# A change to a kernel

A Trainium2 kernel in raw Bass. Each change is traced through the code before it is run; then its result is given, and at the end why.

## The inputs

From the reference program:

~~~python
kernel_name = 'mk_hybrid_d1_jaxref_r8_079c1e'
~~~

The reference program's inputs, by name, type and shape:

~~~text
L0_attn_a_x: float32 [16, 512, 128]
L0_attn_a_norm_w: float32 [128]
L0_attn_a_in_proj_w: float32 [512, 128]
L0_attn_a_conv_w: float32 [256, 4]
L0_attn_a_conv_b: float32 [256]
L0_attn_a_x_proj_w: float32 [40, 256]
L0_attn_a_dt_w: float32 [256, 8]
L0_attn_a_dt_b: float32 [256]
L0_attn_a_A_log: float32 [256, 16]
L0_attn_a_Dp: float32 [256]
L0_attn_a_out_proj_w: float32 [128, 256]
L0_attn_a_ff_w1: float32 [128, 128]
L0_attn_a_ff_b1: float32 [128]
L0_attn_a_ff_w2: float32 [128, 128]
L0_attn_a_ff_b2: float32 [128]
L0_attn_a_ff_ln_w: float32 [128]
L0_attn_a_ff_ln_b: float32 [128]
L0_attn_b_W_in: float32 [128, 128]
L0_attn_b_b_in: float32 [128]
L0_attn_b_B_mat: float32 [128, 16]
L0_attn_b_C_mat: float32 [16, 128]
L0_attn_b_W_B: float32 [128, 128]
L0_attn_b_b_B: float32 [128]
L0_attn_b_W_D: float32 [128, 128]
L0_attn_b_b_D: float32 [128]
L0_attn_b_W_out: float32 [128, 128]
L0_attn_b_b_out: float32 [128]
L0_attn_b_W_ig: float32 [128, 16]
L0_attn_b_b_ig: float32 [16]
L0_attn_b_W_fg: float32 [128, 16]
L0_attn_b_b_fg: float32 [16]
L0_attn_b_gamma: float32 [128]
L0_attn_b_beta: float32 [128]
L0_ffn_w_q: float32 [128, 1024]
L0_ffn_keys: float32 [8, 32, 2, 64]
L0_ffn_w_down: float32 [8192, 128]
L0_ffn_w_up: float32 [8192, 128]
~~~

## The kernel

This version passes the check below. Parts that the changes do not touch are left out, as marked.

~~~python
from contextlib import ExitStack
import concourse.bass as bass
from concourse import mybir
ALU = mybir.AluOpType
ACT = mybir.ActivationFunctionType
F32 = mybir.dt.float32
BF16 = mybir.dt.bfloat16
I32 = mybir.dt.int32
U32 = mybir.dt.uint32
AX_X = mybir.AxisListType.X
P = 128
NB, T = 16, 512
NT = T // P
DI = 256
NH = DI // P
NS = 16
NK = 4
DR = 8
HEADS, KEYS, DK = 8, 32, 64
GR = 2 * HEADS
SIM = GR * KEYS
EPS = 1e-5
EXP_AND_LN = "natural_log_exp_and_others"
GELU_AND_TANH = "gelu_and_others"
SILU = "silu_and_others"
SIGMOID = "sigmoid_and_others"
BC = 2 * NS
PART = (0, 64, 96)
DT0 = 32
IG, FG, BX = 0, 32, 64
NDA = 4
NBC = 3
NP = 4
NCR = 1
BUFFER = [n % NP for n in range(NS)]
HALF = NT // 2
SPREAD = [(0, 0)] + [x for n in range(NS) for x in ((0, n + 1), (1, n)) if x[1] < NS]
LEAD = 3
PRE, CORE, POST = "pre", "core", "post"
OFFSET = {PRE: 1, CORE: 0, POST: -1}
DEPTH = 4
LAST_ITERATION = NB - 1 + DEPTH
LOOP_FROM, LOOP_TO = 5, 15
TURN = 4 * NS
TAPS_SLOT = 5
SLOTS = {
# ... lines 47 to 52 left out
    "pe_out": (POST, (0,)),
    "pe_ff1": (POST, (0,)),
    "pe_ff2": (POST, (5,)),
    "pe_ln_a": (POST, (10,)),
    "pe_turn_e1": (POST, (24,)),
    "pe_sim_e1": (POST, (30, 35, 43, 45)),
    "pe_flip_e1": (POST, (40, 49)),
    "pe_code_e1": (POST, (40, 50)),
    "pe_sum_e1": (POST, (89, 97)),
    "pe_turn_b": (POST, (118,)),
    "pe_xp": (POST, (118,)),
    "pe_gate": (POST, (119,)),
    "pe_y": (POST, (125,)),
    "pe_z": (POST, (138,)),
    "pe_ln_c": (POST, (139,)),
    "pe_turn_e2": (POST, (174,)),
    "pe_sim_e2": (POST, (175, 177, 182, 183)),
    "pe_flip_e2": (POST, (179, 185)),
    "pe_code_e2": (POST, (181, 190)),
    "pe_sum_e2": (POST, (245, 247)),
    "act_rstd_x": (PRE, (0,)),
    "act_rms_x": (PRE, (3,)),
    "act_keep_x": (PRE, (37,)),
    "act_norm_x": (PRE, (8,)),
# ... lines 77 to 85 left out
    "act_out": (POST, (1,)),
    "act_gelu": (POST, (7,)),
    "act_rstd_a": (POST, (8,)),
    "act_rstd_e1": (POST, (18,)),
    "act_norm_e1": (POST, (23,)),
    "act_turn_e1": (POST, (25,)),
    "act_flip_e1": (POST, (43, 49)),
    "act_gelu_e1": (POST, (74, 78)),
    "act_scale_e1": (POST, (76, 85, 87, 92)),
    "act_out_e1": (POST, (92, 101)),
    "act_rstd_b": (POST, (109,)),
    "act_norm_b": (POST, (112,)),
    "act_turn_b": (POST, (123,)),
    "act_xp": (POST, (124,)),
    "act_gate": (POST, (126,)),
    "act_tanh": (POST, (138,)),
    "act_rstd_c": (POST, (139,)),
    "act_rstd_e2": (POST, (157,)),
    "act_norm_e2": (POST, (173,)),
    "act_turn_e2": (POST, (175,)),
    "act_flip_e2": (POST, (180, 190)),
    "act_gelu_e2": (POST, (230, 240)),
    "act_scale_e2": (POST, (243, 246, 246, 247)),
    "act_out_e2": (POST, (250, 252)),
    "dve_stats_x": (PRE, (0,)),
    "dve_square_x": (PRE, (5,)),
    "dve_shift_x": (PRE, (9,)),
# ... lines 113 to 129 left out
    "pool_delta": (PRE, (63,)),
    "pool_x1": (POST, (11,)),
    "pool_x3": (POST, (140,)),
    "pool_fetch_e1": (POST, (56, 58, 63, 66)),
    "pool_fetch_e2": (POST, (205, 222, 223, 234)),
    "sp_xres": (POST, (26,)),
    "sp_store": (POST, (220,)),
}
LAST_SLOTS = {
    "pe_out": (POST, (0,)),
    "pe_ff1": (POST, (0,)),
    "pe_ff2": (POST, (0,)),
    "pe_ln_a": (POST, (9,)),
    "pe_turn_e1": (POST, (22,)),
    "pe_sim_e1": (POST, (22, 25, 31, 36)),
    "pe_flip_e1": (POST, (25, 42)),
    "pe_code_e1": (POST, (26, 48)),
    "pe_sum_e1": (POST, (83, 90)),
    "pe_turn_b": (POST, (116,)),
    "pe_xp": (POST, (121,)),
    "pe_gate": (POST, (124,)),
    "pe_y": (POST, (124,)),
    "pe_z": (POST, (144,)),
    "pe_ln_c": (POST, (147,)),
    "pe_turn_e2": (POST, (173,)),
    "pe_sim_e2": (POST, (175, 179, 182, 186)),
    "pe_flip_e2": (POST, (179, 189)),
    "pe_code_e2": (POST, (181, 190)),
    "pe_sum_e2": (POST, (248, 254)),
    "act_out": (POST, (0,)),
    "act_gelu": (POST, (0,)),
    "act_rstd_a": (POST, (3,)),
    "act_rstd_e1": (POST, (11,)),
    "act_norm_e1": (POST, (23,)),
    "act_turn_e1": (POST, (23,)),
    "act_flip_e1": (POST, (33, 47)),
    "act_gelu_e1": (POST, (76, 79)),
    "act_scale_e1": (POST, (82, 86, 89, 96)),
    "act_out_e1": (POST, (97, 102)),
    "act_rstd_b": (POST, (111,)),
    "act_norm_b": (POST, (113,)),
    "act_turn_b": (POST, (122,)),
    "act_xp": (POST, (124,)),
    "act_gate": (POST, (125,)),
    "act_tanh": (POST, (128,)),
    "act_rstd_c": (POST, (144,)),
    "act_rstd_e2": (POST, (151,)),
    "act_norm_e2": (POST, (169,)),
    "act_turn_e2": (POST, (172,)),
    "act_flip_e2": (POST, (184, 189)),
    "act_gelu_e2": (POST, (218, 250)),
    "act_scale_e2": (POST, (230, 248, 251, 251)),
    "act_out_e2": (POST, (253, 255)),
    "dve_x1": (POST, (6,)),
    "dve_stats_e1": (POST, (10,)),
    "dve_shift_e1": (POST, (20,)),
# ... lines 186 to 204 left out
POOL_STATES = (1, 9, 11)
DVE_STATES = tuple(n for n in range(NS) if n not in POOL_STATES)
def offset(phase, slot):
    return OFFSET[phase] - slot // TURN
def due(stage, i, q, slot):
    phase, slots = SLOTS[stage]
    last = isinstance(i, int) and i >= NB and stage in LAST_SLOTS
    for k, own in enumerate(slots):
        new = LAST_SLOTS[stage][1][k] if last else own
        both = last and i == NB and new // TURN < own // TURN
        for x in (own, new) if both else (new,):
            o = offset(phase, x)
            assert -DEPTH <= o <= OFFSET[phase] and new // TURN <= own // TURN
            if x % TURN == slot and (not isinstance(i, int) or 0 <= i + o < NB):
                yield i + o, (q + o) % 2, k
def at(b, per, k=0):
    return b * per + (k + 1)
def later(b):
    return not (isinstance(b, int) and b == 0)
def second(b):
    return not (isinstance(b, int) and b < 2)
def phases(i):
    return {p for p, o in OFFSET.items() if p != POST and 0 <= i + o < NB}
def run_pipeline(eng, iteration):
    iteration(-1, 1, phases(-1))
    for i in range(LOOP_FROM):
        iteration(i, i % 2, phases(i))
    every = {PRE, CORE}
    with eng.Fori(LOOP_FROM, LOOP_TO - 1, 2) as i:
        iteration(i, LOOP_FROM % 2, every)
        iteration(i + 1, 1 - LOOP_FROM % 2, every)
    for i in range(LOOP_TO, LAST_ITERATION + 1):
        iteration(i, i % 2, phases(i))
def build(nc, A):
    with ExitStack() as ctx:
        def sb(name, shape, dt=F32):
            return ctx.enter_context(nc.sbuf_tensor(name, shape, dt))
        def sem(name):
            return ctx.enter_context(nc.semaphore(name))
# ... lines 244 to 262 left out
        ident16 = sb("ident16", [P, P], BF16)
# ... lines 264 to 306 left out
        class Experts:
            def __init__(self, n):
# ... lines 309 to 327 left out
                self.normed = sem(f"e{n}_normed")
                self.turned = sem(f"e{n}_turned")
                self.turned_sb = sem(f"e{n}_turned_sb")
                self.sim = sem(f"e{n}_sim")
                self.topped = sem(f"e{n}_topped")
                self.masked = sem(f"e{n}_masked")
                self.flipped = sem(f"e{n}_flipped")
                self.flipped_sb = sem(f"e{n}_flipped_sb")
                self.coded = sem(f"e{n}_coded")
                self.picks = sem(f"e{n}_picks")
                self.indexed = sem(f"e{n}_indexed")
                self.opened = sem(f"e{n}_opened")
                self.fetched = [sem(f"e{n}_fetched{t}") for t in range(NT)]
                self.dotted = sem(f"e{n}_dotted")
# ... lines 342 to 346 left out
        e1, e2 = Experts(1), Experts(2)
        bcast = [ctx.enter_context(nc.psum_tensor(f"bcast{k}", [P, 1, T], F32)) for k in range(NBC)]
        ysum = ctx.enter_context(nc.psum_tensor("ysum", [P, NH, T], F32))
        bank = [ctx.enter_context(nc.psum_tensor(f"bank{k}", [P, T], F32)) for k in range(3)]
# ... lines 351 to 442 left out
        def everywhere(row):
            return row.partition_broadcast(P)
# ... lines 445 to 464 left out
        FIRST = len(first_loads) + len(first_padded)
        LOADS = len(loads)
        with nc.Block() as setup:
            @setup.sync
            def _(sp):
                sp.dma_start(x_in[:], A["x"][0]).then_inc(x_loaded, 16)
                for dst, src in first_loads[1::2]:
                    sp.dma_start(dst, src).then_inc(first_in, 16)
                sp.wait_ge(cleared, 1)
                for dst, src in first_padded[1::2]:
                    sp.dma_start(dst, src).then_inc(first_in, 16)
            @setup.gpsimd
            def _(pool):
                pool.memset(ident[:], 0.0).then_inc(made, 1)
                pool.wait_ge(made, 1)
                pool.affine_select(out=ident[:], in_=ident[:], compare_op=ALU.not_equal, fill=1.0, base=0,
                                   pattern=[[-1, P]], channel_multiplier=1).then_inc(made, 1)
                pool.iota(powers_i, pattern=[[2 * KEYS, P // KEYS]], base=127 + 2 * KEYS - 2,
                          channel_multiplier=-2).then_inc(made, 1)
                pool.wait_ge(made, 3)
                pool.tensor_scalar(out=powers_i, in0=powers_i, scalar1=0.0, scalar2=254.0, op0=ALU.max,
                                   op1=ALU.min).then_inc(made, 1)
                pool.wait_ge(made, 4)
                pool.tensor_scalar(out=powers_i, in0=powers_i, scalar1=float(1 << 23), scalar2=None,
                                   op0=ALU.mult).then_inc(made, 1)
                pool.wait_ge(made, 5)
                pool.affine_select(out=powers_f, in_=powers_f, compare_op=ALU.is_ge, fill=0.0, base=0,
                                   pattern=[[-KEYS, P // KEYS]], channel_multiplier=1).then_inc(made, 1)
                pool.wait_ge(made, 6)
                pool.affine_select(out=powers_f, in_=powers_f, compare_op=ALU.is_ge, fill=0.0, base=KEYS - 1,
                                   pattern=[[KEYS, P // KEYS]], channel_multiplier=-1).then_inc(made, 1)
            @setup.vector
            def _(dve):
                for tile in (w_xproj, w_dt, w_gate, w_c):
                    nc.vector.memset(tile[:], 0.0)
                nc.vector.memset(b_gate[:], 0.0).then_inc(cleared, 1)
                for tile in (xrT, split[0], split[1], dbl, gates):
                    nc.vector.memset(tile[:], 0.0)
                nc.vector.memset(dA[:, :, :, 0:1], 0.0)
                nc.vector.memset(eps[:], EPS)
                dve.wait_ge(made, 7)
                nc.vector.tensor_copy(powers[:], powers_f)
                nc.vector.tensor_copy(ident16[:], ident[:])
                nc.vector.tensor_scalar(minus[:], ident[:], -1.0, None, ALU.mult)
                dve.wait_ge(cleared, 1)
                nc.vector.tensor_tensor(pick[:], ident[:, 0:BC], ident[:, PART[1]:PART[1] + BC],
                                        ALU.add).then_inc(cleared, 1)
                dve.wait_ge(cleared, 2)
                nc.vector.tensor_tensor(pick[:], pick[:], ident[:, PART[2]:PART[2] + BC], ALU.add)
            @setup.scalar
            def _(act):
                for dst, src in first_loads[0::2]:
                    act.dma_start(dst, src).then_inc(first_in, 16)
                act.wait_ge(cleared, 1)
                for dst, src in first_padded[0::2]:
                    act.dma_start(dst, src).then_inc(first_in, 16)
        def multiplied(c, n):
            if n in POOL_STATES:
                return pool_read, at(c, len(POOL_STATES), POOL_STATES.index(n))
            return read_out, at(c, len(DVE_STATES), DVE_STATES.index(n))
        def spread_used(c, k):
            w, n = SPREAD[k]
            if w == 0:
                return fed, at(c, NS, n)
            if n in POOL_STATES:
                return c_kept, at(c, len(POOL_STATES), POOL_STATES.index(n))
            return multiplied(c, n)
        block = ctx.enter_context(nc.Block())
        @block.sync
        def _(sp):
            def iteration(i, q, has):
                if isinstance(i, int) and i == -1:
                    for dst, src in loads:
                        sp.dma_start(dst, src).then_inc(weights_in, 16)
                b = {p: i + o for p, o in OFFSET.items()}
                if PRE in has:
                    n = b[PRE]
                    if later(n):
                        sp.wait_ge(p_normed, at(n - 1, 1))
                        sp.wait_ge(p_kept, at(n - 1, 1))
                    if later(n):
                        sp.dma_start(x_in[:], A["x"][n]).then_inc(x_loaded, 16)
                for slot in range(TURN):
                    for m, r, _ in due("sp_xres", i, q, slot):
                        if later(m):
                            sp.wait_ge(x1_done, at(m - 1, 1))
                        sp.dma_start(x_res[:].rearrange("p (a d) -> p a d", a=NT),
                                     A["x"][m]).then_inc(xres_loaded, 16)
                    for m, r, _ in due("sp_store", i, q, slot):
                        sp.wait_ge(e2.added, at(m, 2, 1))
                        sp.dma_start(A["y"][m], x3[r][:]).then_inc(stored, 16)
            run_pipeline(sp, iteration)
            sp.wait_ge(stored, 16 * NB)
        @block.tensor
        def _(pe):
            busy, half_done = {}, set()
            def claim(k, i):
                assert k not in half_done
                if k in busy:
                    s, per, nth, off = busy[k]
                    pe.wait_ge(s, at(i + off, per, nth))
            def fill(k, i, m, stage, step, s, per, nth=0):
                phase, slots = SLOTS[stage]
                busy[k] = (s, per, nth, m - i if isinstance(i, int) else offset(phase, slots[step]))
            def turn(k, src, s):
                for t in range(NT):
                    mm = nc.tensor.transpose(bank[k][:, t * P:(t + 1) * P], src[:, t, :], ident[:])
                mm.then_inc(s, 1)
            def token_major(k, src, weight, rest_of, centring, s):
                for t in range(NT):
                    tok = slice(t * P, (t + 1) * P)
                    nc.tensor.matmul(bank[k][:, tok], src[:, tok], weight[:], start=True, stop=False,
                                     skip_group_check=True)
                    mm = nc.tensor.matmul(bank[k][:, tok], rest_of[:, tok], centring[:], start=False,
                                          stop=True, skip_group_check=True)
                mm.then_inc(s, 1)
            def experts_sim(e, k, i, m, stage, t):
                claim(k, i)
                if t == 0:
                    pe.wait_ge(e.turned_sb, at(m, 1))
                nc.tensor.matmul(bank[k][:], e.xnT[:, t * P:(t + 1) * P], w_sim[:], start=True,
                                 stop=True).then_inc(e.sim, 1)
                fill(k, i, m, stage, t, e.masked, NT, t)
            def experts_flip(e, k, i, m, stage, half):
                claim(k, i)
                pe.wait_ge(e.masked, at(m, NT, (half + 1) * HALF - 1))
                flat = bank[k][:].bitcast(BF16)
                for t in range(HALF):
                    for c in range(SIM // P):
                        mm = nc.tensor.transpose(flat[:, t * SIM + c * P:t * SIM + (c + 1) * P],
                                                 e.mask[:, t, c * P:(c + 1) * P], ident16[:])
                mm.then_inc(e.flipped, 1)
                fill(k, i, m, stage, half, e.flipped_sb, 2, half)
            def experts_code(e, k, i, m, stage, half):
                claim(k, i)
                pe.wait_ge(e.flipped_sb, at(m, 2, half))
                for t in range(HALF):
                    for c in range(SIM // P):
                        at_g = t * GR + c * (P // KEYS)
                        mm = nc.tensor.matmul(bank[k][:, at_g:at_g + P // KEYS], e.flip[:, t, c * P:(c + 1) * P],
                                              powers[:], start=True, stop=True, skip_group_check=True)
                mm.then_inc(e.coded, 1)
                fill(k, i, m, stage, half, e.indexed, 2, half)
            def experts_sum(e, k, i, m, stage, half, residual):
                tiles = slice(half * HALF, (half + 1) * HALF)
                total = bank[k][:].rearrange("p (t d) -> p t d", t=NT)[:, tiles, :]
# ... lines 611 to 615 left out
                nc.tensor.matmul(total, ident[:], residual[:, tiles, :], start=True, stop=False,
                                 skip_group_check=True)
                pe.wait_ge(e.scaled, at(m, NT, (half + 1) * HALF - 1))
                for h in range(HEADS):
                    mm = nc.tensor.matmul(total, ident[:], e.rows[:, tiles, h, P:2 * P], start=False,
                                          stop=(h == HEADS - 1), skip_group_check=True)
                mm.then_inc(e.summed, 1)
                if half == 1:
                    half_done.remove(k)
# ... lines 625 to 638 left out
            def iteration(i, q, has):
# ... lines 640 to 645 left out
                def spread(c, part, k):
                    w, n = SPREAD[k]
                    if k == 0:
                        pe.wait_ge(split_done, at(c, 1))
                    if k >= NBC:
                        pe.wait_ge(*spread_used(c, k - NBC))
                    elif later(c):
                        pe.wait_ge(*spread_used(c - 1, max(x for x in range(2 * NS) if x % NBC == k)))
                    r = w * NS + n
                    nc.tensor.matmul(bcast[k % NBC][:, 0, :], pick[:, r:r + 1].to_broadcast([P, P]), part[:],
                                     start=True, stop=True).then_inc((b_spread, c_spread)[w], 1)
                for slot in range(TURN):
# ... lines 658 to 660 left out
                    if CORE in has and part == 0:
# ... lines 662 to 666 left out
                        for k in [n - 1] * (n > 0) + [n] * (n == NS - 1):
                            pe.wait_ge(*multiplied(c, k))
                            for j in range(NH):
                                mm = nc.tensor.matmul(ysum[:, j, :], ident[:], hp[:, BUFFER[k], j, :],
                                                      start=(k == 0), stop=(k == NS - 1))
                            mm.then_inc(y_sum, 1)
                    for m, r, _ in due("pe_skip", i, q, slot):
                        pe.wait_ge(skip_scaled, at(m, 1))
                        for j in range(NH):
                            nc.tensor.matmul(ysum[:, j, :], ident[:], ucs[r][:, j, :], start=False, stop=False)
                    for m, r, k in due("pe_sim_e2", i, q, slot):
                        experts_sim(e2, 0, i, m, "pe_sim_e2", k)
                    for m, r, k in due("pe_flip_e2", i, q, slot):
                        experts_flip(e2, 0, i, m, "pe_flip_e2", k)
                    for m, r, k in due("pe_code_e2", i, q, slot):
                        experts_code(e2, 0, i, m, "pe_code_e2", k)
                    for m, r, _ in due("pe_turn_x", i, q, slot):
                        claim(0, i)
                        pe.wait_ge(p_normed, at(m, 1))
                        turn(0, xr, p_turned)
                        fill(0, i, m, "pe_turn_x", 0, p_turned_sb, 1)
                    for m, r, k in due("pe_conv", i, q, slot):
# ... lines 689 to 696 left out
                        else:
                            mm = nc.tensor.matmul(bank[0][:], w_res[:, (k - NH) * P:(k - NH + 1) * P],
                                                  xrT[:, NK - 1:NK - 1 + T], start=True, stop=True)
                        mm.then_inc(conv_mm, 1)
                        fill(0, i, m, "pe_conv", k, conv_sb, 2 * NH, k)
                    for m, r, _ in due("pe_xproj", i, q, slot):
                        claim(0, i)
                        pe.wait_ge(silu_done, at(m, 1))
                        for j in range(NH):
                            mm = nc.tensor.matmul(bank[0][:], w_xproj[:, j, :], ucs[r][:, j, :],
                                                  start=(j == 0), stop=(j == NH - 1))
                        mm.then_inc(dbl_mm, 1)
                        fill(0, i, m, "pe_xproj", 0, dbl_sb, 1)
                    for m, r, k in due("pe_rest", i, q, slot):
# ... lines 711 to 721 left out
                    for m, r, _ in due("pe_turn_e2", i, q, slot):
                        claim(0, i)
                        pe.wait_ge(e2.normed, at(m, 1))
                        turn(0, e2.xn, e2.turned)
                        fill(0, i, m, "pe_turn_e2", 0, e2.turned_sb, 1)
# ... lines 727 to 731 left out
                    for m, r, _ in due("pe_out", i, q, slot):
# ... lines 733 to 738 left out
                        for t in range(NT):
                            mm = nc.tensor.matmul(bank[1][:, t * P:(t + 1) * P], xn0[r][:, t, :], ident[:],
                                                  start=False, stop=True, skip_group_check=True)
                        mm.then_inc(a_out, 1)
                        fill(1, i, m, "pe_out", 0, a_out_sb, 1)
                    for m, r, _ in due("pe_ff1", i, q, slot):
                        claim(1, i)
                        pe.wait_ge(a_out_sb, at(m, 1))
                        nc.tensor.matmul(bank[1][:], w_ff1[:], outT[:], start=True, stop=True).then_inc(a_h1, 1)
                        fill(1, i, m, "pe_ff1", 0, a_h1_sb, 1)
                    for m, r, _ in due("pe_ff2", i, q, slot):
# ... lines 750 to 758 left out
                        claim(1, i)
                        pe.wait_ge(e1.normed, at(m, 1))
                        turn(1, e1.xn, e1.turned)
                        fill(1, i, m, "pe_turn_e1", 0, e1.turned_sb, 1)
                    for m, r, k in due("pe_sim_e1", i, q, slot):
                        experts_sim(e1, 1, i, m, "pe_sim_e1", k)
                    for m, r, k in due("pe_flip_e1", i, q, slot):
                        experts_flip(e1, 1, i, m, "pe_flip_e1", k)
                    for m, r, k in due("pe_code_e1", i, q, slot):
                        experts_code(e1, 1, i, m, "pe_code_e1", k)
                    for m, r, _ in due("pe_z", i, q, slot):
                        claim(2, i)
                        pe.wait_ge(b_y_sb, at(m, 1))
                        token_major(2, xnbT, w_y, xpT, centre, b_z)
# ... lines 773 to 784 left out
                    for m, r, _ in due("pe_xp", i, q, slot):
                        claim(2, i)
                        pe.wait_ge(b_turned_sb, at(m, 1))
                        nc.tensor.matmul(bank[2][:], w_xp[:], xnbT[:], start=True, stop=True).then_inc(b_xp_mm, 1)
                        fill(2, i, m, "pe_xp", 0, b_xp_sb, 1)
                    for m, r, _ in due("pe_gate", i, q, slot):
                        claim(2, i)
                        pe.wait_ge(b_xp_sb, at(m, 1))
                        nc.tensor.matmul(bank[2][:], w_gate[:], xpT[:], start=True, stop=True).then_inc(b_gate_mm, 1)
                        fill(2, i, m, "pe_gate", 0, b_fed, 1)
                    for m, r, _ in due("pe_y", i, q, slot):
                        claim(2, i)
                        nc.tensor.matmul(bank[2][:], w_d[:], xpT[:], start=True, stop=False)
                        pe.wait_ge(b_scanned, at(m, 1))
                        nc.tensor.matmul(bank[2][:], w_c[:], gates[:], start=False, stop=True).then_inc(b_y_mm, 1)
                        fill(2, i, m, "pe_y", 0, b_y_sb, 1)
                    for m, r, k in due("pe_sum_e2", i, q, slot):
# ... lines 802 to 804 left out
        def _(act):
            table = [None]
            def needs(name):
                if table[0] != name:
                    act.preload_act_table_set(name)
                    table[0] = name
            def inverse_root(var, ln, out, logged, ln_at, done, scale=1.0):
                nc.scalar.activation(ln[:], var, ACT.Ln, bias=eps[:, 0:1], scale=scale).then_inc(logged, 1)
                act.wait_ge(logged, ln_at)
                nc.scalar.activation(out[:], ln[:], ACT.Exp, scale=-0.5).then_inc(done, 1)
            def normalise(dst, src, scale, offset, s):
                for t in range(NT):
                    op = nc.scalar.activation(dst[:, t, :], src[:, t, :], ACT.Identity, scale=scale[:, t:t + 1],
                                              bias=offset[:, t:t + 1])
                op.then_inc(s, 1)
            def tokens(k):
                return bank[k][:].rearrange("p (t d) -> p t d", t=NT)
            def squared(k, out, total, s, m):
                if later(m):
                    act.wait_ge(s, at(m - 1, 1))
                for t in range(NT):
                    op = nc.scalar.activation(out[:, t, :], tokens(k)[:, t, :], ACT.Square,
                                              accum_out=total[:, t:t + 1])
                op.then_inc(s, 1)
                act.wait_ge(s, at(m, 1))
            def experts_rstd(e, m):
                needs(EXP_AND_LN)
                act.wait_ge(e.stats, at(m, 2, 1))
                inverse_root(e.mv[:, :, 1], e.ln, e.rs, e.logged, at(m, 1), e.rstd)
            def experts_norm(e, rows, m):
                act.wait_ge(e.shifted, at(m, 1))
                if later(m):
                    act.wait_ge(e.turned, at(m - 1, 1))
                    act.wait_ge(e.dotted, at(m - 1, NT, NT - 1))
                normalise(e.xn, rows, e.rs, e.off, e.normed)
            def experts_turned(e, k, m):
                act.wait_ge(e.turned, at(m, 1))
                nc.scalar.activation(e.xnT[:], bank[k][:], ACT.Copy).then_inc(e.turned_sb, 1)
            def experts_flip(e, k, m, half):
                act.wait_ge(e.flipped, at(m, 2, half))
                if half == 1:
                    act.wait_ge(e.coded, at(m, 2, 0))
                elif later(m):
                    act.wait_ge(e.coded, at(m - 1, 2, 1))
                nc.scalar.activation(e.flip[:].rearrange("p t g -> p (t g)"), bank[k][:].bitcast(BF16),
                                     ACT.Copy).then_inc(e.flipped_sb, 1)
            def experts_gelu(e, m, half):
                tiles = slice(half * HALF, (half + 1) * HALF)
                needs(GELU_AND_TANH)
                act.wait_ge(e.dotted, at(m, NT, (half + 1) * HALF - 1))
                nc.scalar.activation(e.act[:, tiles, :], e.dot[:, tiles, :], ACT.Gelu).then_inc(e.gelu, 1)
            def experts_out(e, k, dst, m, half):
                tiles = slice(half * HALF, (half + 1) * HALF)
                act.wait_ge(e.summed, at(m, 2, half))
                nc.scalar.activation(dst[:, tiles, :], tokens(k)[:, tiles, :], ACT.Copy).then_inc(e.added, 1)
            def experts_scale(e, m, t):
                if t % HALF == 0:
                    act.wait_ge(e.weighed, at(m, 2, t // HALF))
                for h in range(HEADS):
                    row = e.rows[:, t, h, P:2 * P]
                    op = nc.scalar.activation(row, row, ACT.Copy, scale=e.coef[:, t, h:h + 1])
                op.then_inc(e.scaled, 1)
            def iteration(i, q, has):
# ... lines 868 to 884 left out
                for slot in range(TURN):
                    n, part = divmod(slot, TURN // NS)
                    if CORE in has and part == 0:
                        for k in range(LEAD + 1) if n == 0 else [n + LEAD] if n + LEAD < NS else []:
                            decays_of(k)
                        if n in POOL_STATES:
# ... lines 891 to 896 left out
                            nc.scalar.activation(c_row[:, k % NCR, :], bcast[SPREAD.index((1, n)) % NBC][:, 0, :],
                                                 ACT.Copy).then_inc(c_kept, 1)
                    for m, r, _ in due("act_rstd_x", i, q, slot):
                        needs(EXP_AND_LN)
# ... lines 901 to 916 left out
                        nc.scalar.activation(outT[:], bank[1][:], ACT.Identity,
                                             bias=b_ff2[:, 0:1]).then_inc(a_out_sb, 1)
                    for m, r, _ in due("act_tanh", i, q, slot):
                        needs(GELU_AND_TANH)
                        act.wait_ge(b_y_mm, at(m, 1))
                        nc.scalar.activation(xnbT[:], bank[2][:], ACT.Tanh, bias=b_d[:, 0:1]).then_inc(b_y_sb, 1)
                    for m, r, k in due("act_flip_e1", i, q, slot):
                        experts_flip(e1, 1, m, k)
                    for m, r, k in due("act_gelu_e1", i, q, slot):
                        experts_gelu(e1, m, k)
                    for m, r, _ in due("act_gelu", i, q, slot):
                        needs(GELU_AND_TANH)
                        act.wait_ge(a_h1, at(m, 1))
                        nc.scalar.activation(h1T[:], bank[1][:], ACT.Gelu, bias=b_ff1[:, 0:1]).then_inc(a_h1_sb, 1)
# ... lines 931 to 966 left out
                    for m, r, _ in due("act_turn_x", i, q, slot):
                        act.wait_ge(p_turned, at(m, 1))
                        nc.scalar.activation(xrT[:, NK - 1:NK - 1 + T], bank[0][:], ACT.Copy).then_inc(p_turned_sb, 1)
                    for m, r, k in due("act_conv", i, q, slot):
                        act.wait_ge(conv_mm, at(m, 2 * NH, k))
# ... lines 972 to 983 left out
                    for m, r, _ in due("act_dbl", i, q, slot):
                        act.wait_ge(dbl_mm, at(m, 1))
                        nc.scalar.activation(dbl[:], bank[0][:], ACT.Copy)
                        nc.scalar.activation(split[r][:], bank[0][:], ACT.Copy).then_inc(dbl_sb, 1)
                    for m, r, k in due("act_split", i, q, slot):
                        act.wait_ge(rest_mm, at(m, 2, k))
                        nc.scalar.activation(split[r][PART[k + 1]:, :], bank[0][PART[k + 1]:, :],
                                             ACT.Copy).then_inc((part2, split_done)[k], 1)
                    for m, r, k in due("act_soft", i, q, slot):
                        act.wait_ge(dt_mm, at(m, NH, k))
# ... lines 994 to 1021 left out
                    for m, r, _ in due("act_turn_b", i, q, slot):
                        act.wait_ge(b_turned, at(m, 1))
                        nc.scalar.activation(xnbT[:], bank[2][:], ACT.Copy).then_inc(b_turned_sb, 1)
                    for m, r, _ in due("act_xp", i, q, slot):
                        act.wait_ge(b_xp_mm, at(m, 1))
# ... lines 1027 to 1033 left out
                    for m, r, _ in due("act_rstd_e2", i, q, slot):
                        experts_rstd(e2, m)
                    for m, r, _ in due("act_norm_e2", i, q, slot):
                        experts_norm(e2, x3[r], m)
                    for m, r, _ in due("act_turn_e2", i, q, slot):
                        experts_turned(e2, 0, m)
                    for m, r, k in due("act_flip_e2", i, q, slot):
                        experts_flip(e2, 0, m, k)
                    for m, r, k in due("act_gelu_e2", i, q, slot):
                        experts_gelu(e2, m, k)
                    for m, r, t in due("act_scale_e2", i, q, slot):
                        experts_scale(e2, m, t)
                    for m, r, k in due("act_out_e2", i, q, slot):
                        experts_out(e2, 1, x3[r], m, k)
# ... lines 1048 to 1050 left out
        def _(dve):
            def statistics(src, st, mv, s, base):
                for t in range(NT):
                    op = nc.vector.bn_stats(st[:, t, :], src[:, t, :])
                op.then_inc(s, 1)
                dve.wait_ge(s, base)
                nc.vector.memset(idle_dve[:], 0.0)
                for t in range(NT):
                    op = nc.vector.bn_aggr(mv[:, t, :], st[:, t, :])
                op.then_inc(s, 1)
            def tokens(k):
                return bank[k][:].rearrange("p (t d) -> p t d", t=NT)
            def negative_mean(out, mv, scale, s):
                nc.vector.scalar_tensor_tensor(out=out[:], in0=mv[:, :, 0], scalar=-1.0, in1=scale[:],
                                               op0=ALU.mult, op1=ALU.mult).then_inc(s, 1)
            def residual(dst, k, scale, rest_of, s):
                for t in range(NT):
                    op = nc.vector.scalar_tensor_tensor(out=dst[:, t, :], in0=tokens(k)[:, t, :],
                                                        scalar=scale[:, t:t + 1], in1=rest_of[:, t, :],
                                                        op0=ALU.mult, op1=ALU.add)
                op.then_inc(s, 1)
            def experts_top(e, k, n, t):
                half, place = divmod(t, HALF)
                dve.wait_ge(e.sim, at(n, NT, t))
                sims = bank[k][:].rearrange("p (g k) -> p g k", g=GR)
                nc.vector.tensor_reduce(e.top[:, t, :], sims, AX_X, ALU.max).then_inc(e.topped, 1)
                if half == 1:
                    dve.wait_ge(e.flipped, at(n, 2, 0))
                elif later(n):
                    dve.wait_ge(e.flipped, at(n - 1, 2, 1))
                dve.wait_ge(e.topped, at(n, NT, t))
                nc.vector.tensor_tensor(e.mask[:, place, :].rearrange("p (g k) -> p g k", g=GR), sims,
                                        e.top[:, t, :].unsqueeze(2).to_broadcast([P, GR, KEYS]),
                                        ALU.is_equal).then_inc(e.masked, 1)
            def experts_index(e, k, n, half):
                tiles = slice(half * HALF, (half + 1) * HALF)
                codes = bank[k][:].bitcast(I32)[:, 0:HALF * GR].rearrange("p (t g) -> p t g", t=HALF)
                dve.wait_ge(e.coded, at(n, 2, half))
                nc.vector.tensor_scalar(e.bits[:, tiles, :], codes, 23, None,
                                        ALU.logical_shift_right).then_inc(e.picks, 1)
# ... lines 1091 to 1100 left out
            def experts_dot(e, n, t):
                dve.wait_ge(e.fetched[t], (n + 1) * (16 * HEADS))
                for h in range(HEADS):
                    row = e.rows[:, t, h, 0:P]
                    op = nc.vector.tensor_tensor_reduce(row, row, e.xn[:, t, :], 1.0, 0.0, ALU.mult, ALU.add,
                                                        e.dot[:, t, h:h + 1])
                op.then_inc(e.dotted, 1)
            def experts_weigh(e, n, half):
                tiles = slice(half * HALF, (half + 1) * HALF)
                dve.wait_ge(e.gelu, at(n, 2, half))
                nc.vector.scalar_tensor_tensor(out=e.coef[:, tiles, :], in0=e.score[:, tiles, :], scalar=0.0,
                                               in1=e.act[:, tiles, :], op0=ALU.max,
                                               op1=ALU.mult).then_inc(e.weighed, 1)
            def scale_taps():
                dve.wait_ge(first_in, 16 * FIRST)
                nc.vector.tensor_scalar(in_t, in_t, norm_w[:, 0:1], None, ALU.mult).then_inc(tapped, 1)
                dve.wait_ge(tapped, 1)
                nc.vector.tensor_copy(w_res[:], in_t[:, DI:2 * DI])
                for k in range(NK):
                    op = nc.vector.tensor_tensor(w_taps[:, k, :], in_t[:, 0:DI], taps[:, k, :], ALU.mult)
                op.then_inc(tapped, 1)
# ... lines 1122 to 1149 left out
                def spread_tile(w, n):
                    return bcast[SPREAD.index((w, n)) % NBC][:].to_broadcast([P, NH, T])
                def feed(c, src, n):
                    if n == 0:
                        dve.wait_ge(du_done, at(c, 1))
                    dve.wait_ge(b_spread, at(c, NS, n))
                    before = [k for k in range(n) if BUFFER[k] == BUFFER[n]]
                    if before:
                        dve.wait_ge(y_sum, at(c, NS, before[-1]))
                    elif later(c):
                        dve.wait_ge(y_sum, at(c - 1, NS, max(k for k in range(NS) if BUFFER[k] == BUFFER[n])))
                    nc.vector.tensor_tensor(hp[:, BUFFER[n], :, :], src[:], spread_tile(0, n),
                                            ALU.mult).then_inc(fed, 1)
# ... lines 1163 to 1264 left out
        def _(pool):
            def fetch(e, n, t):
                if t % HALF == 0:
                    pool.wait_ge(e.indexed, at(n, 2, t // HALF))
                    if later(n):
                        pool.wait_ge(e.summed, at(n - 1, 2, t // HALF))
                    pool.sem_inc(e.opened, 1)
                for h in range(HEADS):
                    pool.indirect_dma_start(
                        e.rows[:, t, h, :], None, A["experts"],
                        bass.IndirectOffsetOnAxis(ap=e.index[:, t, h:h + 1], axis=0)).then_inc(e.fetched[t], 16)
            def iteration(i, q, has):
                if isinstance(i, int) and i == 0:
                    pool.wait_ge(cleared, 8)
                b = {p: i + o for p, o in OFFSET.items()}
                for slot in range(TURN):
                    n, part = divmod(slot, TURN // NS)
                    if CORE in has and part == 0 and n in POOL_STATES:
                        c, k = b[CORE], POOL_STATES.index(n)
                        pool.wait_ge(scanned, at(c, NS, n))
                        pool.wait_ge(c_kept, at(c, len(POOL_STATES), k))
                        state = hp[:, BUFFER[n], :, :]
                        pool.tensor_tensor(state, state,
                                           c_row[:, k % NCR, :].unsqueeze(1).to_broadcast([P, NH, T]),
                                           ALU.mult).then_inc(pool_read, 1)
                    for m, r, _ in due("pool_x1", i, q, slot):
                        rows = x_res[:].rearrange("p (t d) -> p t d", t=NT)
                        pool.wait_ge(xres_loaded, (m + 1) * 16)
                        pool.tensor_tensor(rows, rows, ln_b[:].unsqueeze(1).to_broadcast([P, NT, P]),
                                           ALU.add).then_inc(a_shift, 1)
                    for m, r, _ in due("pool_x3", i, q, slot):
                        pool.wait_ge(e1.added, at(m, 2, 1))
                        pool.wait_ge(b_turned, at(m, 1))
                        pool.tensor_tensor(xnb[:], x2[:], beta[:].unsqueeze(1).to_broadcast([P, NT, P]),
                                           ALU.add).then_inc(c_shift, 1)
                    for m, r, _ in due("pool_delta", i, q, slot):
                        pool.wait_ge(dt_log, at(m, 1))
                        pool.tensor_tensor(delta[r][:], delta[r][:], du[r][:], ALU.add).then_inc(delta_done, 1)
                        pool.wait_ge(delta_done, at(m, 1))
                        if second(m):
                            pool.wait_ge(fed, at(m - 2, NS, NS - 1))
                        pool.tensor_tensor(du[r][:], delta[r][:], ucs[r][:, 0:NH, :], ALU.mult).then_inc(du_done, 1)
                    for m, r, t in due("pool_fetch_e2", i, q, slot):
                        fetch(e2, m, t)
                    for m, r, t in due("pool_fetch_e1", i, q, slot):
                        fetch(e1, m, t)
            run_pipeline(pool, iteration)
def kernel(**inputs):
# ... lines 1313 to 1315 left out
    def a(name):
        return np.asarray(inputs["L0_attn_a_" + name])
    def b(name):
        return np.asarray(inputs["L0_attn_b_" + name])
    def f(name):
        return np.asarray(inputs["L0_ffn_" + name])
    def halves(v):
        return v.reshape(NH, P, -1).transpose(1, 0, 2)
# ... lines 1324 to 1349 left out
    tensors = {k: nc.dram_tensor("in_" + k, v.shape, mybir.dt.from_np(v.dtype), kind="ExternalInput").ap()
               for k, v in data.items()}
    tensors["x"] = tensors["x"].rearrange("b (t p) d -> b p t d", p=P)
    y = nc.dram_tensor("y", (NB, T, P), F32, kind="ExternalOutput").ap()
# ... lines 1354 to 1357 left out
~~~

## The check

Each version is built for the chip and then run in the instruction-level simulator with its race detector on. The run must end, and the outputs must be finite and agree with the reference within bounds. A version can fail by a data race, a semaphore race, a deadlock, NaN or inf, wrong values, a read of memory that it has not written, or a refusal by the build. The simulator fills memory that was never written with NaN and refuses most reads of bytes that still belong to an earlier tile.

## Change 1, to the kernel above

~~~diff
--- before.py
+++ after.py
@@ -34,6 +34,7 @@
 NCR = 1
 BUFFER = [n % NP for n in range(NS)]
 HALF = NT // 2
+FLIPS = 16 * HALF * (SIM // P)
 SPREAD = [(0, 0)] + [x for n in range(NS) for x in ((0, n + 1), (1, n)) if x[1] < NS]
 LEAD = 3
 PRE, CORE, POST = "pre", "core", "post"
@@ -56,7 +57,6 @@
     "pe_ln_a": (POST, (10,)),
     "pe_turn_e1": (POST, (24,)),
     "pe_sim_e1": (POST, (30, 35, 43, 45)),
-    "pe_flip_e1": (POST, (40, 49)),
     "pe_code_e1": (POST, (40, 50)),
     "pe_sum_e1": (POST, (89, 97)),
     "pe_turn_b": (POST, (118,)),
@@ -67,7 +67,6 @@
     "pe_ln_c": (POST, (139,)),
     "pe_turn_e2": (POST, (174,)),
     "pe_sim_e2": (POST, (175, 177, 182, 183)),
-    "pe_flip_e2": (POST, (179, 185)),
     "pe_code_e2": (POST, (181, 190)),
     "pe_sum_e2": (POST, (245, 247)),
     "act_rstd_x": (PRE, (0,)),
@@ -89,7 +88,7 @@
     "act_rstd_e1": (POST, (18,)),
     "act_norm_e1": (POST, (23,)),
     "act_turn_e1": (POST, (25,)),
-    "act_flip_e1": (POST, (43, 49)),
+    "sp_flip_e1": (POST, (43, 49)),
     "act_gelu_e1": (POST, (74, 78)),
     "act_scale_e1": (POST, (76, 85, 87, 92)),
     "act_out_e1": (POST, (92, 101)),
@@ -103,7 +102,7 @@
     "act_rstd_e2": (POST, (157,)),
     "act_norm_e2": (POST, (173,)),
     "act_turn_e2": (POST, (175,)),
-    "act_flip_e2": (POST, (180, 190)),
+    "sp_flip_e2": (POST, (180, 190)),
     "act_gelu_e2": (POST, (230, 240)),
     "act_scale_e2": (POST, (243, 246, 246, 247)),
     "act_out_e2": (POST, (250, 252)),
@@ -142,7 +141,6 @@
     "pe_ln_a": (POST, (9,)),
     "pe_turn_e1": (POST, (22,)),
     "pe_sim_e1": (POST, (22, 25, 31, 36)),
-    "pe_flip_e1": (POST, (25, 42)),
     "pe_code_e1": (POST, (26, 48)),
     "pe_sum_e1": (POST, (83, 90)),
     "pe_turn_b": (POST, (116,)),
@@ -153,7 +151,6 @@
     "pe_ln_c": (POST, (147,)),
     "pe_turn_e2": (POST, (173,)),
     "pe_sim_e2": (POST, (175, 179, 182, 186)),
-    "pe_flip_e2": (POST, (179, 189)),
     "pe_code_e2": (POST, (181, 190)),
     "pe_sum_e2": (POST, (248, 254)),
     "act_out": (POST, (0,)),
@@ -162,7 +159,7 @@
     "act_rstd_e1": (POST, (11,)),
     "act_norm_e1": (POST, (23,)),
     "act_turn_e1": (POST, (23,)),
-    "act_flip_e1": (POST, (33, 47)),
+    "sp_flip_e1": (POST, (33, 47)),
     "act_gelu_e1": (POST, (76, 79)),
     "act_scale_e1": (POST, (82, 86, 89, 96)),
     "act_out_e1": (POST, (97, 102)),
@@ -176,7 +173,7 @@
     "act_rstd_e2": (POST, (151,)),
     "act_norm_e2": (POST, (169,)),
     "act_turn_e2": (POST, (172,)),
-    "act_flip_e2": (POST, (184, 189)),
+    "sp_flip_e2": (POST, (184, 189)),
     "act_gelu_e2": (POST, (218, 250)),
     "act_scale_e2": (POST, (230, 248, 251, 251)),
     "act_out_e2": (POST, (253, 255)),
@@ -331,8 +328,8 @@
                 self.sim = sem(f"e{n}_sim")
                 self.topped = sem(f"e{n}_topped")
                 self.masked = sem(f"e{n}_masked")
+                self.opened_flip = sem(f"e{n}_opened_flip")
                 self.flipped = sem(f"e{n}_flipped")
-                self.flipped_sb = sem(f"e{n}_flipped_sb")
                 self.coded = sem(f"e{n}_coded")
                 self.picks = sem(f"e{n}_picks")
                 self.indexed = sem(f"e{n}_indexed")
@@ -532,6 +529,18 @@
         block = ctx.enter_context(nc.Block())
         @block.sync
         def _(sp):
+            def flip(e, n, half):
+                sp.wait_ge(e.masked, at(n, NT, (half + 1) * HALF - 1))
+                sp.sem_inc(e.opened_flip, 1)
+                if half == 1:
+                    sp.wait_ge(e.coded, at(n, 2, 0))
+                elif later(n):
+                    sp.wait_ge(e.coded, at(n - 1, 2, 1))
+                sp.sem_inc(e.opened_flip, 1)
+                for t in range(HALF):
+                    for c in range(SIM // P):
+                        chunk = slice(c * P, (c + 1) * P)
+                        sp.dma_start_transpose(e.flip[:, t, chunk], e.mask[:, t, chunk]).then_inc(e.flipped, 16)
             def iteration(i, q, has):
                 if isinstance(i, int) and i == -1:
                     for dst, src in loads:
@@ -550,6 +559,10 @@
                             sp.wait_ge(x1_done, at(m - 1, 1))
                         sp.dma_start(x_res[:].rearrange("p (a d) -> p a d", a=NT),
                                      A["x"][m]).then_inc(xres_loaded, 16)
+                    for m, r, k in due("sp_flip_e2", i, q, slot):
+                        flip(e2, m, k)
+                    for m, r, k in due("sp_flip_e1", i, q, slot):
+                        flip(e1, m, k)
                     for m, r, _ in due("sp_store", i, q, slot):
                         sp.wait_ge(e2.added, at(m, 2, 1))
                         sp.dma_start(A["y"][m], x3[r][:]).then_inc(stored, 16)
@@ -585,19 +598,9 @@
                 nc.tensor.matmul(bank[k][:], e.xnT[:, t * P:(t + 1) * P], w_sim[:], start=True,
                                  stop=True).then_inc(e.sim, 1)
                 fill(k, i, m, stage, t, e.masked, NT, t)
-            def experts_flip(e, k, i, m, stage, half):
-                claim(k, i)
-                pe.wait_ge(e.masked, at(m, NT, (half + 1) * HALF - 1))
-                flat = bank[k][:].bitcast(BF16)
-                for t in range(HALF):
-                    for c in range(SIM // P):
-                        mm = nc.tensor.transpose(flat[:, t * SIM + c * P:t * SIM + (c + 1) * P],
-                                                 e.mask[:, t, c * P:(c + 1) * P], ident16[:])
-                mm.then_inc(e.flipped, 1)
-                fill(k, i, m, stage, half, e.flipped_sb, 2, half)
             def experts_code(e, k, i, m, stage, half):
                 claim(k, i)
-                pe.wait_ge(e.flipped_sb, at(m, 2, half))
+                pe.wait_ge(e.flipped, at(m, 2, half) * FLIPS)
                 for t in range(HALF):
                     for c in range(SIM // P):
                         at_g = t * GR + c * (P // KEYS)
@@ -676,8 +679,6 @@
                             nc.tensor.matmul(ysum[:, j, :], ident[:], ucs[r][:, j, :], start=False, stop=False)
                     for m, r, k in due("pe_sim_e2", i, q, slot):
                         experts_sim(e2, 0, i, m, "pe_sim_e2", k)
-                    for m, r, k in due("pe_flip_e2", i, q, slot):
-                        experts_flip(e2, 0, i, m, "pe_flip_e2", k)
                     for m, r, k in due("pe_code_e2", i, q, slot):
                         experts_code(e2, 0, i, m, "pe_code_e2", k)
                     for m, r, _ in due("pe_turn_x", i, q, slot):
@@ -762,8 +763,6 @@
                         fill(1, i, m, "pe_turn_e1", 0, e1.turned_sb, 1)
                     for m, r, k in due("pe_sim_e1", i, q, slot):
                         experts_sim(e1, 1, i, m, "pe_sim_e1", k)
-                    for m, r, k in due("pe_flip_e1", i, q, slot):
-                        experts_flip(e1, 1, i, m, "pe_flip_e1", k)
                     for m, r, k in due("pe_code_e1", i, q, slot):
                         experts_code(e1, 1, i, m, "pe_code_e1", k)
                     for m, r, _ in due("pe_z", i, q, slot):
@@ -840,14 +839,6 @@
             def experts_turned(e, k, m):
                 act.wait_ge(e.turned, at(m, 1))
                 nc.scalar.activation(e.xnT[:], bank[k][:], ACT.Copy).then_inc(e.turned_sb, 1)
-            def experts_flip(e, k, m, half):
-                act.wait_ge(e.flipped, at(m, 2, half))
-                if half == 1:
-                    act.wait_ge(e.coded, at(m, 2, 0))
-                elif later(m):
-                    act.wait_ge(e.coded, at(m - 1, 2, 1))
-                nc.scalar.activation(e.flip[:].rearrange("p t g -> p (t g)"), bank[k][:].bitcast(BF16),
-                                     ACT.Copy).then_inc(e.flipped_sb, 1)
             def experts_gelu(e, m, half):
                 tiles = slice(half * HALF, (half + 1) * HALF)
                 needs(GELU_AND_TANH)
@@ -920,8 +911,6 @@
                         needs(GELU_AND_TANH)
                         act.wait_ge(b_y_mm, at(m, 1))
                         nc.scalar.activation(xnbT[:], bank[2][:], ACT.Tanh, bias=b_d[:, 0:1]).then_inc(b_y_sb, 1)
-                    for m, r, k in due("act_flip_e1", i, q, slot):
-                        experts_flip(e1, 1, m, k)
                     for m, r, k in due("act_gelu_e1", i, q, slot):
                         experts_gelu(e1, m, k)
                     for m, r, _ in due("act_gelu", i, q, slot):
@@ -1037,8 +1026,6 @@
                         experts_norm(e2, x3[r], m)
                     for m, r, _ in due("act_turn_e2", i, q, slot):
                         experts_turned(e2, 0, m)
-                    for m, r, k in due("act_flip_e2", i, q, slot):
-                        experts_flip(e2, 0, m, k)
                     for m, r, k in due("act_gelu_e2", i, q, slot):
                         experts_gelu(e2, m, k)
                     for m, r, t in due("act_scale_e2", i, q, slot):
@@ -1075,9 +1062,9 @@
                 sims = bank[k][:].rearrange("p (g k) -> p g k", g=GR)
                 nc.vector.tensor_reduce(e.top[:, t, :], sims, AX_X, ALU.max).then_inc(e.topped, 1)
                 if half == 1:
-                    dve.wait_ge(e.flipped, at(n, 2, 0))
+                    dve.wait_ge(e.flipped, at(n, 2, 0) * FLIPS)
                 elif later(n):
-                    dve.wait_ge(e.flipped, at(n - 1, 2, 1))
+                    dve.wait_ge(e.flipped, at(n - 1, 2, 1) * FLIPS)
                 dve.wait_ge(e.topped, at(n, NT, t))
                 nc.vector.tensor_tensor(e.mask[:, place, :].rearrange("p (g k) -> p g k", g=GR), sims,
                                         e.top[:, t, :].unsqueeze(2).to_broadcast([P, GR, KEYS]),
~~~

### Trace

1. The hunks, in order.
   - `FLIPS = 16 * HALF * (SIM // P)` is added. With `NT = 4`, `HALF = 2`, `SIM = 512`, this is 16 * 2 * 4 = 128.
   - `SLOTS` and `LAST_SLOTS`: `pe_flip_e1`, `pe_flip_e2` go. `act_flip_e1`, `act_flip_e2` become `sp_flip_e1`, `sp_flip_e2` with the same numbers.
   - `Experts`: `flipped_sb` goes and `opened_flip` comes; the semaphore count is unchanged.
   - Sync queue: new `flip`, which waits on `masked` and `coded`, increments `opened_flip`, and issues eight `dma_start_transpose` from `e.mask` to `e.flip`, each adding 16 to `e.flipped`. It is called in the slot loop between `sp_xres` and `sp_store`.
   - Tensor queue: `experts_flip` goes, with its claim and fill of bank 0 or 1. `experts_code` waits on `e.flipped` times `FLIPS`.
   - Scalar queue: `experts_flip` goes with its waits on `flipped` and `coded`.
   - Vector queue: `experts_top` scales its two `flipped` waits by `FLIPS`.

2. Operands of the new DMA. `e.mask[:, t, chunk]` and `e.flip[:, t, chunk]` are [128, 128] slices. The old code transposed the mask with `ident16` into a BF16 view, and copied a BF16 view into `e.flip`, so both look like 2-byte data (the allocations are in the partly left-out `__init__`). The Trainium skill's DMA page asks for an SP or ACT issuer, an SBUF destination, a 2-byte dtype and a partition count that is a multiple of 16. SP, SBUF and 128 partitions satisfy the printed parts of that. In the printed code only SP issues transposes, so the hazard of two transposing streams does not arise from it.

3. Semaphore arithmetic. Half 0 of item 0 adds 8 * 16 = 128, and `at(0, 2, 0) * FLIPS` = 128. Half 1 of item 0 takes the count to 256 = `at(0, 2, 1) * 128`. A middle trip, n = 7 half 0, gives 15 * 128 = 1920; the last, n = 15 half 1, gives 32 * 128 = 4096. Every wait asks for the full sum of a group.

4. Could a later group's early increments fill an earlier group's count? Half 1 is issued after `sp.wait_ge(e.coded, at(n, 2, 0))`, and `coded` is raised after the PE has seen all 128 of half 0. Half 0 of item n is issued after `coded` of half 1 of item n-1. Groups of one `e` never overlap, so no wait can be met by a mixture.

5. Data ordering on `e.mask` and `e.flip`. The mask of tokens 0 and 1 is written before `masked` reaches 2, on which SP waits; tokens 2 and 3 overwrite the places only after `flipped` holds the whole of half 0. `e.flip` is overwritten only after `coded` of the previous half. These orders hold.

6. PSUM banks after the removal. In bank 1 the order is now sim 0 (slot 30), sim 1 (35), code 0 (40), sim 2 (43), sim 3 (45), code 1 (50). `claim` in code 0 waits for `masked` of token 1, from the fill made by sim 1; sim 2 waits for `indexed` of half 0. Each reader of the bank is awaited, so losing the flip's fill opens nothing.

7. Queue order on SP is now load-bearing, since the PE waits on it. Does anything before `flip` in the SP program need a later PE step? With `TURN = 64`, positions in iteration i are:
   - start: the load of x for i+1, waiting on `p_normed` and `p_kept` of item i.
   - `sp_xres` 26: slot 26, m = i-1.
   - `sp_store` 220: 220 - 192 = 28, offset -1 - 3 = -4, so slot 28, m = i-4.
   - `sp_flip_e1` 43 and 49: slots 43 and 49, m = i-1.
   - `sp_flip_e2` 180 and 190: slots 52 and 62, m = i-3.

   The textual order inside one slot is irrelevant here, because the slots differ: the store stands ahead of both e1 flips.

8. First trips. For i = 0 to 3, `due("sp_store", ...)` yields nothing, since i-4 is negative. For i = 1, `sp_flip_e1` runs for m = 0 with no store before it. The loads wait on `p_normed` and `p_kept` of item i, raised by `act_norm_x` (8) and `act_keep_x` (37) in iteration i-1. No printed obstacle appears in these trips.

9. Iteration 4, on SP. Slot 28 yields the store with m = 0: `sp.wait_ge(e2.added, at(m, 2, 1))`, that is, at least 2. Iteration 4 is a plain integer below `NB`, so `last` is false and the printed `SLOTS` value applies; the left-out part of `LAST_SLOTS` does not matter. SP can issue `flip(e1, 3, 0)` only after that wait.

10. Who raises `e2.added`? `experts_out` on ACT does, at `act_out_e2` (250, 252): 250 - 192 = 58 and 252 - 192 = 60, offset -4. For m = 0 both fall in ACT's iteration 4. Each waits on `act.wait_ge(e.summed, at(m, 2, half))`. The second increment needs `e2.summed` >= 2.

11. Who raises `e2.summed`? `experts_sum` on the PE does, through `mm.then_inc(e.summed, 1)`, at `pe_sum_e2` (245, 247): slots 53 and 55, offset -4, so m = 0 in the PE's iteration 4.

12. What stands before those on the PE? In iteration 4 at slot 40, `pe_code_e1` with m = 3, half 0 runs `pe.wait_ge(e.flipped, at(m, 2, half) * FLIPS)`, that is, `e1.flipped` >= 7 * 128 = 896. Items 0 to 2 contribute 6 * 128 = 768. The missing 128 come only from `flip(e1, 3, 0)`, at SP's slot 43 of iteration 4. A queue's waits block what follows on it, so the PE cannot reach slot 53.

13. The loop closes: SP at slot 28 waits for `e2.added`, which ACT raises after `e2.summed`, which the PE raises at slot 55, after slot 40, which waits for SP's slot 43. Could another producer break it? The printed code has no other increment of `e2.added` or of `e1.flipped`, and part of `iteration` is left out, but the stage names and slots fix these. Before the change the PE and ACT made the flips themselves, so a late SP store held back only later loads.

14. The e2 flips at SP slots 52 and 62 also lie behind the blocked store. The DVE order of its tops is in the left-out `iteration` and need not be known.

15. Weighing. Data order, counts and bank claims close. The cycle of steps 9 to 13 holds on every schedule, because it uses only program order and semaphore thresholds, and it is met at iteration 4. A build refusal of the transpose finds no support in the printed operands. The forecast is a hang, with SP stuck at the first output store and the PE stuck at `experts_code` of e1 for item 3.

Verdict before the run: it deadlocks (chance of passing: 3 in 100).

### Result

The version deadlocked.

~~~text
DeadlockException: Deadlock detected!
simulate(): machine quiescent with 33 timeline(s) still parked — deadlock:
  core 0 I-1868: parked on SemWait { wait: SyncWait { sync_type: semaphore, id: 111, ant_name: Some("e1_flipped"), wait_mode: sem_ge_imm, wait_value: Some(896), wait_reg: None }, receive_overhead_ns: 29 }
  core 0 I-267: parked on SemWait { wait: SyncWait { sync_type: semaphore, id: 151, ant_name: Some("e2_added"), wait_mode: sem_ge_imm, wait_value: Some(2), wait_reg: None }, receive_overhead_ns: 0 }
  core 0 I-4590: parked on SemWait { wait: SyncWait { sync_type: semaphore, id: 179, ant_name: Some("dt_mm"), wait_mode: sem_ge_imm, wait_value: Some(11), wait_reg: None }, receive_overhead_ns: 4 }
  core 0 I-7329: parked on SemWait { wait: SyncWait { sync_type: semaphore, id: 112, ant_name: Some("e1_coded"), wait_mode: sem_ge_imm, wait_value: Some(7), wait_reg: None }, receive_overhead_ns: 7 }
[cut]
~~~

## Trying a fix

Steps 9 to 13 found this fault. `e2_added` at 2 is SP's store of item 0 at slot 28; `e1_flipped` at 896 is the PE in `experts_code` for item 3. SP needs the store behind its flips, in the drain as well, where the `LAST_SLOTS` entries are not printed.

~~~diff
--- before.py
+++ after.py
@@ -133,5 +133,5 @@
     "pool_fetch_e2": (POST, (205, 222, 223, 234)),
     "sp_xres": (POST, (26,)),
-    "sp_store": (POST, (220,)),
+    "sp_store": (POST, (255,)),
 }
 LAST_SLOTS = {
@@ -200,4 +200,6 @@
     "pool_fetch_e2": (POST, (203, 209, 219, 227)),
 }
+for stage in ("sp_xres", "sp_store"):
+    LAST_SLOTS[stage] = SLOTS[stage]
 POOL_STATES = (1, 9, 11)
 DVE_STATES = tuple(n for n in range(NS) if n not in POOL_STATES)
~~~

Position 255 keeps offset -4 and the parity of `x3[r]`, but puts the store at slot 63, behind the flips at 43, 49, 52 and 62. The drain's flips, at most at slot 61, also precede it, and `sp_xres` stays at 26. The store still waits for the same `e2.added`, so data order holds. The remaining risk is a fault the early stop hid: large semaphore counts, or a left-out wait. The printed orders show none. Chance of passing: 83 in 100.

The patched version passed the check.

The pass confirms that the store in slot 63 breaks the cycle; the patched version was not run on a chip. The patch cures the fault and keeps the DMA transposes. It gives up issuing the store ahead of the flips. The `LAST_SLOTS` loop guesses at left-out entries, and so does "`sp_xres` stays at 26" for the drain. That hunk is not proven needed. "So data order holds" also rests on left-out lines: `e2.added` orders the store after the writes of its own item, but the wait that keeps a later item from overwriting `x3[r]` before the store has read it is not printed. The pass supports it.

## Why change 1 failed

The rule is that a queue's waits block all that follows on it, so no wait ahead of the flips on SP may need a matmul that needs those flips. It comes from program order and the semaphore thresholds alone. Before the change the PE and ACT made the flips, and no matmul waited for SP to issue one. The Trainium skill's DMA page says a semaphore wait sits on the issuing sequencer before dispatch, so a chip would hang too (not run).

The trace in hindsight. The forecast was right, by the true cause. Step 13 decided it, with steps 9 and 12 giving the two thresholds.

One side remark is false. Step 13: "held back only later loads". The printed SP program also has later stores behind a late store, since `sp_store` recurs each iteration, and the closing `sp.wait_ge(stored, 16 * NB)`. The finding does not depend on it.

Step 2 leans on the left-out allocations for the 2-byte dtype. The patched version keeps the transposes, and it was built and passed. Steps 4 to 6, on overlap of groups, mask reuse and bank claims, are supported by that pass in the simulator.

To carry over. When work moves onto another engine's queue, list all the waits that stand ahead of it on that queue, those of earlier iterations too, and check that none needs the moved work, directly or through a step on another queue that waits for it.
